# A change to a kernel

A Trainium2 kernel in raw Bass. Each change is traced through the code before it is run; then its result is given, and at the end why.

## The inputs

The reference program's inputs, by name, type and shape:

~~~text
x: float32 [16, 56, 256]
ctx_1024: float32 [16, 1500, 128]
mask_BxS2_bf1: bool [16, 1500]
L0_xattn_Wq: float32 [256, 2048]
L0_xattn_Wk: float32 [128, 1024]
L0_xattn_Wv: float32 [128, 1024]
L0_xattn_Wo: float32 [2048, 256]
L0_ffn_factors: float32 [8, 256, 256]
L0_ffn_bias: float32 [256]
L1_xattn_Wq: float32 [256, 2048]
L1_xattn_Wk: float32 [128, 2048]
L1_xattn_Wv: float32 [128, 2048]
L1_xattn_Wo: float32 [2048, 256]
L1_xattn_gq: float32 [128]
L1_xattn_gk: float32 [128]
L1_ffn_w_router: float32 [256, 16]
L1_ffn_we1: float32 [16, 256, 128]
L1_ffn_we3: float32 [16, 256, 128]
L1_ffn_we2: float32 [16, 128, 256]
L1_ffn_ws1: float32 [256, 512]
L1_ffn_ws3: float32 [256, 512]
L1_ffn_ws2: float32 [512, 256]
~~~

## The kernel

This version passes the check below. Parts that the changes do not touch are left out, as marked.

~~~python
import collections
import itertools
from collections import namedtuple
from contextlib import ExitStack
import concourse.bass as bass
from concourse import mybir
F32 = mybir.dt.float32
F32R = mybir.dt.float32r
BF16 = mybir.dt.bfloat16
U8 = mybir.dt.uint8
ALU = mybir.AluOpType
ACT = mybir.ActivationFunctionType
AX = mybir.AxisListType
B, QS, D = 16, 56, 256
S, C = 1500, 128
H, HD, G0 = 16, 128, 8
KT, NT = 125, 12
QW, HALF = H * QS, H * QS // 2
TT, NTT = 112, 8
KC = D // 128
# ... lines 21 to 28 left out
NG = 4
# ... lines 30 to 51 left out
def job_at(kind, b, i):
    return JOBS.index(Job(kind, b, i))
# ... lines 54 to 57 left out
ORDER = [("S", 0, 0), ("S", 0, 1), ("S", 1, 0), ("S", 1, 1), ("D", 0, 0), ("E", 0, 0), ("E", 0, 1)]
ORDER += [("S", t, half) for t in range(2, NT) for half in range(2)]
assert len(ORDER) % 3 == 0
def need(eng, sem, value):
    if isinstance(value, int) and value <= 0:
        return
    eng.wait_ge(sem, value)
def layer_norm_vector(dve, m, s):
# ... lines 66 to 68 left out
    for j in range(NTT):
        dve.bn_aggr(m.meanvar[:, j, :], m.stats[:, j, :]).then_inc(s.ln_aggr, 1)
    dve.wait_ge(s.ln_aggr, NTT)
    dve.tensor_scalar(m.vareps[:, :], m.meanvar[:, :, 1], LN_EPS, None, ALU.add).then_inc(s.ln_var, 1)
    dve.wait_ge(s.ln_std, 1)
    dve.reciprocal(m.rstd[:, :], m.std[:, :]).then_inc(s.ln_rstd, 1)
    dve.wait_ge(s.ln_rstd, 1)
    for j in range(NTT):
        dve.tensor_scalar(m.xn[:, j, :], m.x[:, j, :], m.meanvar[:, j, 0:1], m.rstd[:, j:j + 1],
                          ALU.subtract, ALU.mult).then_inc(s.xn, 1)
def layer_norm_scalar(act, m, s):
    act.wait_ge(s.ln_var, 1)
    act.activation(m.std[:, :], m.vareps[:, :], ACT.Sqrt).then_inc(s.ln_std, 1)
LN_SEMAPHORES = ["ln_stats", "ln_aggr", "ln_var", "ln_std", "ln_rstd", "xn"]
def semaphores(sem, tag, names):
# ... lines 84 to 91 stand in the diff
    PRE += [("T", 0, 0), ("T", 0, 1)] if h == NT + 2 else []
PRE_RING = [job for job in PRE if job[0] not in "MT"]
PRE_SIDE = [job for job in PRE if job[0] in "MT"]
NPRE = 5
def copied_by(job):
    kind, half, i = job
    return {"fold": "dve", "gram": "dve", "valid": "dve", "turn": "dve"}.get(kind) or ("dve" if half == 0 and i % 2 else "act")
# ... lines 99 to 106 stand in the diff
        bk = [ctx.enter_context(nc.psum_tensor(f"{tag}_bk{i}", [128, 512], F32)) for i in range(NPRE)]
        side = [ctx.enter_context(nc.psum_tensor(f"{tag}_side{i}", [128, 512], F32)) for i in range(3)]
# ... lines 109 to 115 stand in the diff
        stats, meanvar = sb("stats", [TT, NTT, 6], F32), sb("meanvar", [TT, NTT, 2], F32)
        vareps, std, rstd = sb("vareps", [TT, NTT], F32), sb("std", [TT, NTT], F32), sb("rstd", [TT, NTT], F32)
        msum = sb("msum", [KT, B], F32)
# ... lines 119 to 124 stand in the diff
        pair = lambda buf, i: buf[:, 2 * i:2 * i + 2, :, :].rearrange("p h k c -> p (h k c)")
        q_rows = lambda half, h: m.qs[:, 8 * half:8 * half + 8, h, :]
        q_first = m.qs[:, 0, :, :].rearrange("p h q -> p (h q)")
# ... lines 128 to 140 stand in the diff
            sp.dma_start(m.land[:, :], a.ctxT[:, 0, :]).then_inc(s.ld_land, 16)
# ... lines 142 to 148 stand in the diff
        def _(act):
            def root(half):
                four = slice(4 * half, 4 * half + 4)
                act.wait_ge(s.ln_var, half + 1)
                act.activation(std[:, four], vareps[:, four], ACT.Sqrt).then_inc(s.ln_std, 1)
# ... lines 154 to 162 stand in the diff
                    act.activation(m.chi0[:, :], m.land[:, :], ACT.Copy).then_inc(s.ctx_hi, 1)
                if job == ("q", 1, 0):
                    act.wait_ge(s.on_act, copied(("q", 0, 14)))
                    act.wait_ge(s.on_dve, copied(("q", 0, 15)))
                    act.activation(m.qhi0[:, :], q_first, ACT.Copy).then_inc(s.q_hi, 1)
                if job == ("q", 1, 5):
                    act.wait_ge(s.ld_nat, 16)
                    act.wait_ge(s.ready, PRE_RING.index(("turn", 1, 1)) + 1)
                    act.activation(m.xq[:, :, :].bitcast(F32R), nat[:, :, :], ACT.Copy).then_inc(s.nat_hi, 1)
                if kind == "fold":
                    act.wait_ge(s.ready, n)
                    act.activation(pair(fold_hi, i), bank[:, :], ACT.Copy, scale=SCALE).then_inc(s.f_hi, 1)
                elif kind == "gram":
                    act.wait_ge(s.ready, n)
                    act.activation(m.norm_hi[:, 512 * i:512 * i + 512], bank[:, :], ACT.Copy).then_inc(s.g_hi, 1)
                elif kind == "turn":
                    act.wait_ge(s.ready, n)
                    act.activation(xhi[:, i, half_of(half)], bank[:, 0:HALF], ACT.Copy).then_inc(s.x_hi, 1)
                elif kind == "q" and copied_by(job) == "act":
                    act.wait_ge(s.ready, n)
                    act.activation(q_rows(half, i), bank[:, 0:HALF].rearrange("p (b q) -> p b q", q=QS), ACT.Copy).then_inc(s.on_act, 1)
        @block.gpsimd
        def _(pool):
            for i in range(NLOW):
                pool.wait_ge(s.ctx_hi, 1)
                cols = slice(S // NLOW * i, S // NLOW * (i + 1))
                pool.tensor_tensor(m.clo0[:, cols], m.land[:, cols], m.chi0[:, cols].bitcast(F32), ALU.subtract).then_inc(s.ctx_lo, 1)
            pool.wait_ge(s.q_hi, 1)
            pool.tensor_tensor(m.qlo0[:, :], q_first, m.qhi0[:, :].bitcast(F32), ALU.subtract).then_inc(s.q_lo, 1)
        @block.vector
        def _(dve):
            def norm_sums(half):
                tiles = range(4 * half, 4 * half + 4)
                for j in tiles:
                    dve.bn_stats(stats[:, j, :], m.x[:, j, :]).then_inc(s.ln_stats, 1)
                for j in tiles:
                    dve.wait_ge(s.ln_stats, j + 1)
                    dve.bn_aggr(meanvar[:, j, :], stats[:, j, :]).then_inc(s.ln_aggr, 1)
                four = slice(4 * half, 4 * half + 4)
                dve.wait_ge(s.ln_aggr, 4 * half + 4)
                dve.tensor_scalar(vareps[:, four], meanvar[:, four, 1], LN_EPS, None, ALU.add).then_inc(s.ln_var, 1)
            def norm_rows(half):
                four = slice(4 * half, 4 * half + 4)
                dve.wait_ge(s.ln_std, half + 1)
# ... lines 207 to 215 stand in the diff
                bank, n = side_of(job), PRE_SIDE.index(job)
                dve.wait_ge(s.side_pe, n + 1)
                if kind == "M":
                    t, cols = i // 2, half_of(i % 2)
                    bias = m.mask_bias[:, 0, t:t + 1]
                    if t == 0:
                        dve.wait_ge(s.const, 5)
                        dve.tensor_scalar(m.top[:, cols], bank[0:KT, 0:HALF], bias, None, ALU.add).then_inc(s.side_dve, 1)
                    else:
                        dve.wait_ge(s.side_dve, n - 1)
                        dve.scalar_tensor_tensor(m.top[:, cols], bank[0:KT, 0:HALF], bias, m.top[:, cols], ALU.add, ALU.max).then_inc(s.side_dve, 1)
                else:
                    turned = bank[0:TT, 0:4 * KT].rearrange("p (j k) -> p j k", k=KT)
# ... lines 229 to 243 stand in the diff
            dve.memset(m.eps[:, :], RMS_EPS).then_inc(s.const, 1)
            for job in PRE:
                kind, half, i = job
                if kind in "MT":
# ... lines 248 to 271 stand in the diff
                if kind == "fold":
                    dve.wait_ge(s.f_hi, i + 1)
                    dve.scalar_tensor_tensor(pair(fold_lo, i), bank[:, :], SCALE, pair(fold_hi, i).bitcast(F32),
                                             ALU.mult, ALU.subtract).then_inc(s.on_dve, 1)
                elif kind == "gram":
                    dve.wait_ge(s.g_hi, i + 1)
                    cols = slice(512 * i, 512 * i + 512)
                    dve.tensor_tensor(m.norm_lo[:, cols], bank[:, :], m.norm_hi[:, cols].bitcast(F32),
                                      ALU.subtract).then_inc(s.on_dve, 1)
                elif kind == "valid":
                    dve.tensor_scalar(m.valid[:, :], bank[:, 0:B], 1.0, None, ALU.min).then_inc(s.on_dve, 1)
                elif kind == "turn":
                    dve.wait_ge(s.x_hi, 2 * half + i + 1)
                    dve.tensor_tensor(xlo[:, i, half_of(half)], bank[:, 0:HALF], xhi[:, i, half_of(half)].bitcast(F32),
                                      ALU.subtract).then_inc(s.on_dve, 1)
                else:
                    dve.tensor_copy(q_rows(half, i), bank[:, 0:HALF].rearrange("p (b q) -> p b q", q=QS)).then_inc(s.on_dve, 1)
        @block.tensor
        def _(pe):
            def side_job(job):
                kind, half, i = job
                bank, n = side_of(job), PRE_SIDE.index(job)
                need(pe, s.side_dve, n - 2)
                if kind == "M":
                    if i == 0:
                        pe.wait_ge(s.ctx_hi, 1)
                        pe.wait_ge(s.q_hi, 1)
                    t = i // 2
                    last = pe.matmul(bank[0:KT, 0:HALF], m.chi0[:, KT * t:KT * t + KT], m.qhi0[:, half_of(i % 2)], start=True, stop=True)
                else:
                    if i == 0:
                        pe.wait_ge(s.side_dve, 2 * NT)
                    for c in range(4):
                        j = 4 * i + c
                        last = pe.transpose(bank[0:TT, KT * c:KT * c + KT], m.top[:, TT * j:TT * j + TT], m.ident[0:KT, 0:KT])
                last.then_inc(s.side_pe, 1)
            for job in PRE:
                kind, half, i = job
                if kind in "MT":
                    side_job(job)
                    continue
                n = PRE_RING.index(job)
                bank = bk[n % NPRE]
                if n >= NPRE:
# ... lines 316 to 322 stand in the diff
                                         wkT0[:, h // 2, :], start=True, stop=True)
                elif kind == "gram":
                    pe.wait_ge(s.ld_w1, 16)
                    for c in range(4):
                        h = 4 * i + c
                        last = pe.matmul(bank[:, 128 * c:128 * c + 128], wkT1[:, h, :], wkT1[:, h, :], start=True, stop=True)
                elif kind == "valid":
                    pe.wait_ge(s.mcount, 2)
# ... lines 331 to 341 stand in the diff
                    for kc in range(KC):
                        pe.matmul(bank[:, 0:HALF], fold_lo[:, i, kc, :], xhi[:, kc, half_of(half)], start=kc == 0, stop=False)
                        pe.matmul(bank[:, 0:HALF], fold_hi[:, i, kc, :], xlo[:, kc, half_of(half)], start=False, stop=False)
                        last = pe.matmul(bank[:, 0:HALF], fold_hi[:, i, kc, :], xhi[:, kc, half_of(half)],
                                         start=False, stop=kc == KC - 1)
                last.then_inc(s.ready, 1)
# ... lines 348 to 354 left out
def first_attention(nc, m, a, tag, sem):
    s = semaphores(sem, tag, [
        "ld_land", "ld_nat0", "ld_nat1", "ctx_hi", "ctx_lo", "q_hi", "q_lo", "nat_hi", "xq", "shift",
# ... lines 358 to 360 left out
    with ExitStack() as ctx:
# ... lines 362 to 366 left out
        nat = [m.spare[0:KT, 0:NT * C].rearrange("p (t c) -> p t c", c=C), sb("nat1", [KT, NT, C], F32)]
        xq = m.xq
# ... lines 369 to 372 left out
        top, negmax = m.top, m.negmax
# ... lines 374 to 376 left out
        msq = sb("msq", [KT, NT, H], F32)
# ... lines 378 to 381 left out
        def bank_of(kind, t, half):
            return slots[:, ORDER.index((kind, t, half)) % 3, :]
        def wait_bank(pe, b, kind, t, half):
            at = ORDER.index((kind, t, half)) - 3
            while True:
# ... lines 387 to 393 left out
                if kind == "D" and b > 0:
# ... lines 395 to 402 left out
                eng.wait_ge(s.side_dve, number(n, "MTNA"))
        @block.sync
        def _(sp):
            def load_land(b):
                sp.wait_ge(s.ctx_lo, NLOW * (b - 1))
# ... lines 408 to 414 stand in the diff
                if b + 1 < B:
                    load_land(b + 1)
            sp.wait_ge(s.ctx_lo, NLOW * (B - 1))
            sp.dma_start(m.wvT[:, :, :], a.wvT0).then_inc(s.ld_wv, 16)
            sp.wait_ge(s.pv, NT * (B - 1))
# ... lines 420 to 422 left out
        def _(act):
            def high_parts(b):
                need(act, s.ld_land, 16 * (b - 1))
                if b >= 2:
                    act.wait_ge(s.scores, 2 * NT * (b - 1))
                    act.wait_ge(s.side_pe, last_of(b - 2, "NA") + 1)
                act.activation(chi[b % 2][:, :], land[:, :], ACT.Copy).then_inc(s.ctx_hi, 1)
                act.activation(qhi[b % 2][:, :], m.qs[:, b, :, :].rearrange("p h q -> p (h q)"), ACT.Copy).then_inc(s.q_hi, 1)
            def nat_high(b):
                act.wait_ge((s.ld_nat0, s.ld_nat1)[b % 2], 16 * ((b + 1) // 2))
                act.wait_ge(s.side_dve, number(last_of(b - 1, "NA"), "MTNA"))
                act.activation(xq[:, :, :].bitcast(F32R), nat[b % 2][:, :, :], ACT.Copy).then_inc(s.nat_hi, 1)
# ... lines 435 to 453 left out
                for i in range(2):
                    act.wait_ge(s.scores, 2 * (NT * b + t) + i + 1)
                    act.activation(P[t % NP][:, HALF * i:HALF * i + HALF], bank_of("S", t, i)[0:KT, 0:HALF], ACT.Exp,
                                   bias=m.mask_bias[:, b, t:t + 1]).then_inc(s.probs, 1)
            def values_out(b):
# ... lines 459 to 466 stand in the diff
                        high_parts(b + 2)
                    for tile in tile_ahead(1, b, t):
                        exp(*tile)
                    for n in STEP_JOBS[b, t]:
# ... lines 471 to 481 left out
        def _(pool):
            def context_low(b, i):
                pool.wait_ge(s.ctx_hi, b)
                cols = slice(S // NLOW * i, S // NLOW * (i + 1))
                pool.tensor_tensor(clo[b % 2][:, cols], land[:, cols], chi[b % 2][:, cols].bitcast(F32),
                                   ALU.subtract).then_inc(s.ctx_lo, 1)
            def query_low(b):
                pool.wait_ge(s.q_hi, b)
                if b >= 2:
                    pool.wait_ge(s.scores, 2 * NT * (b - 1))
                pool.tensor_tensor(qlo[b % 2][:, :], m.qs[:, b, :, :].rearrange("p h q -> p (h q)"),
                                   qhi[b % 2][:, :].bitcast(F32), ALU.subtract).then_inc(s.q_lo, 1)
# ... lines 494 to 518 left out
        def _(dve):
            def keep_max(n):
# ... lines 521 to 525 left out
                if t == 0:
                    dve.tensor_scalar(top[:, cols], bank, bias, None, ALU.add).then_inc(s.side_dve, 1)
                else:
                    dve.wait_ge(s.side_dve, number(job_at("M", b, JOBS[n].i - 2), "MTNA"))
                    dve.scalar_tensor_tensor(top[:, cols], bank, bias, top[:, cols], ALU.add, ALU.max).then_inc(s.side_dve, 1)
            def turn_max(n):
# ... lines 532 to 536 left out
                if i == 1:
                    dve.wait_ge(s.side_dve, number(n, "MTNA"))
                    need(dve, s.scores, 2 * NT * (b - 1))
                    dve.tensor_tensor(shift[b % 2][:, :].rearrange("p (j c) -> p j c", c=TT),
                                      negmax[:, :].unsqueeze(2).to_broadcast([TT, QBLK, TT]),
# ... lines 542 to 555 stand in the diff
                else:
                    need(dve, s.sum_act, at + 1 - NPROD_ACT)
                    to, t = prod_act[at % NPROD_ACT], i
                dve.wait_ge(s.side_pe, n + 1)
                bank = side[n % 3][0:KT, :].rearrange("p (h c) -> p h c", c=C)
                xt = xq[:, t, :].bitcast(F32)
                dve.tensor_tensor(to[:, :, :], bank, xt.unsqueeze(1).to_broadcast([KT, 4, C]),
                                  ALU.mult).then_inc(s.side_dve, 1)
# ... lines 564 to 580 left out
            def invert(b):
                dve.wait_ge(s.den, b + 1)
                dve.reciprocal(m.inv[0:QBLK, :], bank_of("D", 0, 0)[0:QBLK, 0:TT]).then_inc(s.inv, 1)
            def normalise(b):
                dve.wait_ge(s.o_raw, b + 1)
                o = m.qs[:, b, :, :].rearrange("p (a h) q -> p a (h q)", a=2)
                for half in range(2):
# ... lines 588 to 593 stand in the diff
                    if t == 0 and b > 0:
                        if b + 1 < B:
                            side_job(jobs[0])
                            jobs = jobs[1:]
                        invert(b - 1)
                        twice_less_high(b)
# ... lines 600 to 609 left out
        def _(pe):
            def scores_half(b, t, half):
                if half == 0 and t == 0:
                    need(pe, s.ctx_lo, NLOW * b)
                    need(pe, s.q_lo, b)
# ... lines 615 to 623 left out
            def values_half(b, t, half):
# ... lines 625 to 630 left out
                last = pe.matmul(psO[:, half, 0:HALF], nat[b % 2][:, t, :], P[t % NP][:, cols], start=t == 0, stop=t == NT - 1)
                if half == 1:
                    last.then_inc(s.pv, 1)
            def sums(b):
                pe.wait_ge(s.acc, (NT - 1) * (b + 1))
                wait_bank(pe, b + 1, "D", 0, 0)
                out = bank_of("D", 0, 0)
# ... lines 638 to 641 left out
            def spread(b):
                pe.wait_ge(s.inv, b + 1)
                for half in range(2):
                    wait_bank(pe, b + 1, "E", 0, half)
                    out = bank_of("E", 0, half)
                    for j in range(4):
                        last = pe.matmul(out[:, TT * j:TT * j + TT], m.ident[:, 4 * half + j:4 * half + j + 1].to_broadcast([128, 128]), m.inv[:, :],
                                         start=True, stop=True)
                    last.then_inc(s.spread, 1)
            def side_job(n):
# ... lines 652 to 655 left out
                if kind == "M":
                    t, half = i // 2, i % 2
                    if i == 0:
                        pe.wait_ge(s.ctx_hi, b)
                        pe.wait_ge(s.q_hi, b)
                    last = pe.matmul(bank[0:KT, 0:HALF], chi[b % 2][:, KT * t:KT * t + KT],
                                     qhi[b % 2][:, HALF * half:HALF * half + HALF], start=True, stop=True)
                elif kind == "T":
                    if i == 0:
                        side_done(pe, last_of(b - 1, "M"))
                    for c in range(4):
                        j = 4 * i + c
                        last = pe.transpose(bank[0:TT, KT * c:KT * c + KT], top[:, TT * j:TT * j + TT], m.ident[0:KT, 0:KT])
                elif kind == "V":
                    pe.wait_ge(s.ld_wv, 16)
                    pe.wait_ge(s.ld_wo, 16)
                    for c in range(2):
                        last = pe.matmul(bank[:, D * c:D * c + D], m.wvT[:, i, :], m.vo[:, 2 * i + c, :], start=True, stop=True)
# ... lines 674 to 702 left out
def second_attention(nc, m, a, tag, sem):
    s = semaphores(sem, tag, [
        "ld_land", "ld_nat0", "ld_nat1", "ctx_hi", "ctx_lo", "q_hi", "q_lo", "scores", "scaled", "probs", "pv", "acc",
        "den", "inv", "o_raw", "o_done", "fold_pe", "fold_act", "fold_dve", "y_pe", "y_act"])
    LAG, NP = 2, 3
    with ExitStack() as ctx:
# ... lines 709 to 713 left out
        nat = [m.nat0, sb("nat1", [KT, NT, C], F32)]
# ... lines 715 to 727 left out
        def _(sp):
            def load_land(b):
                need(sp, s.ctx_lo, b)
                sp.dma_start(land[:, :], a.ctxT[:, bass.ds(b, 1), :]).then_inc(s.ld_land, 16)
            def load_nat(b, par):
                need(sp, s.pv, NT * (b - 1))
                sp.dma_start(nat[par][:, :, :], a.ctxN[bass.ds(b, 1), :, :, :]).then_inc((s.ld_nat0, s.ld_nat1)[par], 16)
# ... lines 735 to 742 left out
        def _(act):
            def high_parts(b, par):
                need(act, s.ld_land, 16 * b)
                need(act, s.scores, NT * (b - 1))
                act.activation(chi[par][:, :], land[:, :], ACT.Copy).then_inc(s.ctx_hi, 1)
                act.activation(qhi[par][:, :], m.qs[:, bass.ds(b, 1), :, :].rearrange("p o h q -> p (o h q)"),
                               ACT.Copy).then_inc(s.q_hi, 1)
# ... lines 750 to 761 left out
            def body(b, par, nxt, nxt2):
                for t in range(NT):
                    if b == 0 and t == 3:
                        high_parts(1, 1)
                    if t == NT - LAG and nxt2:
                        high_parts(b + 2, par)
# ... lines 768 to 773 left out
            high_parts(0, 0)
# ... lines 775 to 780 left out
            act.wait_ge(s.ctx_lo, B)
            for i in range(KC):
# ... lines 783 to 785 left out
        def _(pool):
            def low_parts(b, par):
                pool.wait_ge(s.ctx_hi, b + 1)
                pool.tensor_tensor(clo[par][:, :], land[:, :], chi[par][:, :].bitcast(F32), ALU.subtract).then_inc(s.ctx_lo, 1)
# ... lines 790 to 806 left out
        def _(dve):
            def scale_scores(b, par, t):
# ... lines 809 to 812 left out
                dve.tensor_tensor(scaled[t % 2][:, :].rearrange("p (a h q) -> p a h q", a=2, q=QS), src,
                                  rk.to_broadcast([KT, 2, H // 2, QS]), ALU.mult).then_inc(s.scaled, 1)
            def query_low(b, par):
                dve.wait_ge(s.q_hi, b + 1)
                dve.tensor_tensor(qlo[par][:, :], m.qs[:, bass.ds(b, 1), :, :].rearrange("p o h q -> p (o h q)"),
                                  qhi[par][:, :].bitcast(F32), ALU.subtract).then_inc(s.q_lo, 1)
# ... lines 819 to 823 left out
            def normalise(b):
                dve.wait_ge(s.o_raw, b + 1)
                o = m.qs[:, bass.ds(b, 1), :, :].rearrange("p o (a h) q -> p (o a) (h q)", a=2)
                for half in range(2):
                    dve.wait_ge(s.inv, 2 * b + half + 1)
                    dve.tensor_tensor(o[:, half, :], inv[:, half, :], o[:, half, :], ALU.mult).then_inc(s.o_done, 1)
# ... lines 830 to 854 left out
        def _(pe):
            def scores_half(b, par, t, half):
                if half == 0:
                    if t == 0:
                        pe.wait_ge(s.ctx_lo, b + 1)
                        pe.wait_ge(s.q_lo, b + 1)
# ... lines 861 to 869 left out
            def values_half(b, par, t, half):
# ... lines 871 to 879 left out
                last = pe.matmul(psO[:, half, 0:HALF], nat[par][:, t, :], P[t % NP][:, cols], start=t == 0, stop=t == NT - 1)
# ... lines 881 to 902 left out
            def fold(i):
# ... lines 904 to 906 left out
                for c in range(2):
                    last = pe.matmul(fold_bank(i)[:, D * c:D * c + D], m.wvT1[:, 2 * i + c, :], m.vo[:, 2 * i + c, :], start=True, stop=True)
                last.then_inc(s.fold_pe, 1)
            def values_fold(i, heads):
                for h in heads:
                    last = pe.matmul(slots[:, 0, i, 0:HALF], m.vo[:, h, 128 * i:128 * i + 128], m.qs[:, 0:8, h, :], start=h == 0, stop=h == H - 1)
                return last
            for i in range(5):
                fold(i)
# ... lines 916 to 918 left out
            for i in range(5, 8):
                fold(i)
# ... lines 921 to 925 left out
            values_fold(0, range(4, H)).then_inc(s.y_pe, 1)
            values_fold(1, range(H)).then_inc(s.y_pe, 1)
MID = [("y", 0, 0), ("y", 0, 1), ("y", 1, 0), ("o", 0, 0), ("o", 0, 1), ("ya", 1, 1)]
MID += [("t1", 0, 0), ("t1", 0, 1), ("f", 0, 0), ("f", 0, 1), ("y", 1, 1), ("t2", 0, 0), ("t2", 0, 1), ("o", 1, 0), ("o", 1, 1)]
for h in range(H + 1):
    MID += [("q", 0, h)] if h < H else []
# ... lines 932 to 934 left out
for h in range(H + 6):
    MID += [("q", 1, h)] if h < H else []
    MID += [("ms", 1, h - 1)] if 1 <= h <= H else []
    MID += [("r", 0, h - 5)] if 5 <= h < H + 5 else []
    MID += [("k", 0, h - 6)] if h >= 6 else []
for h in range(H + 1):
    MID += [("r", 1, h)] if h < H else []
# ... lines 942 to 945 left out
def taken(job):
    return sum(TAKEN_BY[j[0]] == TAKEN_BY[job[0]] for j in RING[:RING.index(job) + 1])
def layer_norm_half_vector(dve, m, s, half):
# ... lines 949 to 951 left out
    for j in tiles:
        dve.wait_ge(s.ln_stats, j + 1)
        dve.bn_aggr(m.meanvar[:, j, :], m.stats[:, j, :]).then_inc(s.ln_aggr, 1)
    four = slice(4 * half, 4 * half + 4)
    dve.wait_ge(s.ln_aggr, 4 * half + 4)
    dve.tensor_scalar(m.vareps[:, four], m.meanvar[:, four, 1], LN_EPS, None, ALU.add).then_inc(s.ln_var, 1)
    dve.wait_ge(s.ln_std, half + 1)
    dve.reciprocal(m.rstd[:, four], m.std[:, four]).then_inc(s.ln_rstd, 1)
    dve.wait_ge(s.ln_rstd, half + 1)
    for j in tiles:
        dve.tensor_scalar(m.xn[:, j, :], m.x[:, j, :], m.meanvar[:, j, 0:1], m.rstd[:, j:j + 1],
                          ALU.subtract, ALU.mult).then_inc(s.xn, 1)
# ... lines 964 to 967 left out
def between_layers(nc, m, a, tag, sem):
    s1 = semaphores(sem, tag + "1", LN_SEMAPHORES)
    s2 = semaphores(sem, tag + "2", LN_SEMAPHORES)
    s = semaphores(sem, tag, ["ld_fac", "ld_bias", "ld_wq", "ld_wk", "ld_g", "ld_next", "ready", "on_act", "on_dve", "fac", "gain",
                 "zero", "ident_r", "bias", "rk_std", "rk_inv", "sq", "ms", "std", "rinv", "r_hi", "r_lo", "qn"])
    with ExitStack() as ctx:
# ... lines 974 to 976 left out
        fac = sb("fac", [128, KC, RANK, D], F32)
        fsum = sb("fsum", [128, KC, D], F32)
        bias = sb("bias", [TT, D], F32)
# ... lines 980 to 995 left out
        def _(sp):
            sp.dma_start(fac[:, :, :, :], a.factors).then_inc(s.ld_fac, 16)
            sp.dma_start(bias[:, :], a.bias.to_broadcast([TT, D])).then_inc(s.ld_bias, 16)
            sp.dma_start(gains[:, :], a.gains).then_inc(s.ld_g, 16)
            sp.dma_start(wq[:, :, :], a.wq1).then_inc(s.ld_wq, 16)
# ... lines 1001 to 1004 left out
            sp.wait_ge(s.ready, RING.index(("y", 1, 1)) + 1)
# ... lines 1006 to 1008 left out
        def _(pool):
# ... lines 1010 to 1013 left out
            for half in range(2):
                pool.wait_ge(s1.xn, 4 * half + 4)
                four = m.x[:, 4 * half:4 * half + 4, :]
                pool.tensor_tensor(four, four, bias[:, :].unsqueeze(1).to_broadcast([TT, 4, D]), ALU.add).then_inc(s.bias, 1)
        @block.scalar
        def _(act):
            def root(half):
                act.wait_ge(s.ms, H * half + H)
                act.activation(std[half][:, :], bk[7][0:H, 0:HALF], ACT.Sqrt, bias=m.eps[0:H, 0:1], scale=1.0 / HD).then_inc(s.std, 1)
            def round_inverse(half):
                act.wait_ge(s.rinv, half + 1)
                act.wait_ge(s.zero, 4)
                act.activation(rhi[half][0:H, :], rinv[half][:, :], ACT.Copy).then_inc(s.r_hi, 1)
            act.activation(ident_r[:, :], m.ident[:, :], ACT.Copy).then_inc(s.ident_r, 1)
            for job in MID:
# ... lines 1029 to 1045 left out
                act.wait_ge(s.ready, RING.index(job) + 1)
                if kind == "y":
                    act.activation(yT[:, i, cols], bank[:, 0:HALF], ACT.Copy).then_inc(s.on_act, 1)
                elif kind in ("t1", "t2"):
                    act.activation(m.xnT[:, i, cols], bank[:, 0:HALF], ACT.Copy).then_inc(s.on_act, 1)
                elif kind == "q":
                    need(act, s.ms, H * half + i - 1)
                    act.activation(sq[i % 2][:, :], bank[:, 0:HALF], ACT.Square).then_inc(s.sq, 1)
                    act.activation(qs_of(half, i), wide(bank), ACT.Copy).then_inc(s.on_act, 1)
                else:
                    act.activation(qs_of(half, i), wide(bank), ACT.Copy).then_inc(s.on_act, 1)
        @block.vector
        def _(dve):
            def invert(half):
# ... lines 1060 to 1063 left out
                dve.tensor_tensor(rlo[half][0:H, :], rinv[half][:, :], rhi[half][0:H, :].bitcast(F32), ALU.subtract).then_inc(s.r_lo, 1)
# ... lines 1065 to 1067 left out
            dve.tensor_scalar(gain[:, :], gains[:, 0:1], gains[:, 1:2], SCALE, ALU.mult, ALU.mult).then_inc(s.gain, 1)
            for job in RING:
# ... lines 1070 to 1079 left out
                dve.wait_ge(s.ready, RING.index(job) + 1)
                if kind == "o":
                    two = m.x[:, 4 * half + 2 * i:4 * half + 2 * i + 2, :]
                    dve.tensor_tensor(two, bank[0:TT, :].rearrange("p (j d) -> p j d", d=D), two, ALU.add).then_inc(s.on_dve, 1)
                    if i == 1:
                        dve.wait_ge(s.on_dve, taken(job))
                        layer_norm_half_vector(dve, m, s1, half)
                elif kind == "f":
                    dve.wait_ge(s.bias, half + 1)
                    two = m.x[:, 4 * half + 2 * i:4 * half + 2 * i + 2, :]
                    dve.scalar_tensor_tensor(two, bank[0:TT, :].rearrange("p (j d) -> p j d", d=D), float(RANK) ** -0.5, two,
                                             ALU.mult, ALU.add).then_inc(s.on_dve, 1)
                    if i == 1:
                        dve.wait_ge(s.on_dve, taken(job))
                        dve.wait_ge(s1.xn, 4 * half + 4)
                        layer_norm_half_vector(dve, m, s2, half)
                else:
                    need(dve, s.ready, RING.index(("k", half, i - 2)) + 1 if i >= 2 else 0)
                    if half == 1 and i < 2:
                        dve.wait_ge(s.ready, RING.index(("k", 0, H - 2 + i)) + 1)
                    dve.wait_ge(s.on_act, taken(("q", half, i)))
                    dve.scalar_tensor_tensor(qn[i % 2][:, :].rearrange("p (b q) -> p b q", q=QS), wide(bank), gain[:, 0:1],
                                             qs_of(half, i), ALU.mult, ALU.mult).then_inc(s.on_dve, 1)
# ... lines 1103 to 1105 left out
        def _(pe):
            for job in MID:
                kind, half, i = job
                cols = slice(HALF * half, HALF * half + HALF)
                if kind == "ms":
                    pe.wait_ge(s.sq, H * half + i + 1)
                    if half == 1 and i == 0:
                        pe.wait_ge(s.std, 1)
                    pe.matmul(bk[7][:, 0:HALF], m.row_of[:, 127 - i:255 - i], sq[i % 2][:, :], start=i == 0, stop=i == H - 1).then_inc(s.ms, 1)
# ... lines 1115 to 1117 left out
                if n >= NRING and job != ("y", 1, 1):
                    old = RING[n - NRING]
                    pe.wait_ge(s.on_act if TAKEN_BY[old[0]] == "act" else s.on_dve, taken(old))
# ... lines 1121 to 1126 left out
                elif kind == "o":
                    pe.wait_ge(s.on_act, taken(("y", half, 1)))
# ... lines 1129 to 1131 left out
                elif kind in ("t1", "t2"):
                    pe.wait_ge((s1 if kind == "t1" else s2).xn, 4 * half + 4)
# ... lines 1134 to 1136 left out
                elif kind == "f":
                    pe.wait_ge(s.on_act, taken(("t1", half, 1)))
# ... lines 1139 to 1144 left out
                elif kind == "q":
                    pe.wait_ge(s.on_act, taken(("t2", half, 1)))
                    if half == 0 and i == 0:
                        pe.wait_ge(s.ld_wq, 16)
# ... lines 1149 to 1157 left out
                else:
                    pe.wait_ge(s.on_dve, taken(("r", half, i)))
                    pe.wait_ge(s.ld_wk, 16)
                    last = pe.matmul(bank[:, 0:HALF], wkT[:, i, :], qn[i % 2][:, :], start=True, stop=True)
                last.then_inc(s.ready, 1)
# ... lines 1163 to 1172 left out
    return next(g for g, (units, half) in enumerate(GROUPS) if u in units)
# ... lines 1174 to 1177 left out
def after_attention(nc, m, a, out, tag, sem):
    s = semaphores(sem, tag, LN_SEMAPHORES + ["ld_r", "ld_e", "pad", "o_pe", "o_dve", "y_pe", "y_act", "t_pe", "t_act", "x_hi", "x_lo",
                 "route", "logit", "exp", "best", "rest", "rt", "cw", "w_hi", "w_lo", "h1", "h3", "silu", "hid", "h_hi", "h_lo", "y", "add", "st_out"])
    with ExitStack() as ctx:
# ... lines 1182 to 1191 left out
        top = sb("top", [TT, NTT], F32)
# ... lines 1193 to 1229 left out
        def _(act):
# ... lines 1231 to 1235 left out
            def tokens_high(half):
                for kc in range(KC):
                    n = 2 * half + kc
                    act.wait_ge(s.t_pe, n + 1)
                    act.activation(m.xnT[:, kc, half_of(half)], bank_t(n)[:, 0:HALF], ACT.Copy).then_inc(s.t_act, 1)
                act.wait_ge(s.t_act, 2 * half + 2)
                act.activation(xhi[:, :, half_of(half)], m.xnT[:, :, half_of(half)], ACT.Copy).then_inc(s.x_hi, 1)
# ... lines 1243 to 1282 left out
        def _(pool):
            def weights_low(e):
# ... lines 1285 to 1287 left out
                pool.tensor_tensor(wlo[e % NW][:, :], we[e % NWE][:, :], whi[e % NW][:, :].bitcast(F32), ALU.subtract).then_inc(s.w_lo, 1)
            def tokens_low(half):
                pool.wait_ge(s.x_hi, half + 1)
                pool.tensor_tensor(xlo[:, :, half_of(half)], m.xnT[:, :, half_of(half)], xhi[:, :, half_of(half)].bitcast(F32),
                                   ALU.subtract).then_inc(s.x_lo, 1)
# ... lines 1293 to 1301 left out
        def _(dve):
            def rows_in(half):
                for i in range(2 * half, 2 * half + 2):
                    dve.wait_ge(s.o_pe, i + 1)
                    two = m.x[:, 2 * i:2 * i + 2, :]
                    dve.tensor_tensor(two, bank_o(i)[0:TT, :].rearrange("p (j d) -> p j d", d=D), two, ALU.add).then_inc(s.o_dve, 1)
                dve.wait_ge(s.o_dve, 2 * half + 2)
            def hidden(u):
# ... lines 1310 to 1312 left out
                dve.tensor_tensor(hid[u % NHID][:, :], bank_h3(u)[:, 0:HALF], silu[u % 2][:, :], ALU.mult).then_inc(s.hid, 1)
            def hidden_low(u):
# ... lines 1315 to 1317 left out
                dve.tensor_tensor(hlo[u % NPART][:, :], hid[u % NHID][:, :], hhi[u % NPART][:, :].bitcast(F32),
                                  ALU.subtract).then_inc(s.h_lo, 1)
            def add_rows(g, i):
# ... lines 1321 to 1324 left out
                for j in range(2 * i, 2 * i + 2):
                    weight = 1.0 / (TOPK + 1.0) if e < SHARED else cw[:, 4 * half + j, e - SHARED:e - SHARED + 1]
                    row = m.x[:, 4 * half + j, :]
                    dve.scalar_tensor_tensor(row, bank_out(half, j), weight, row, ALU.mult, ALU.add).then_inc(s.add, 1)
            def norm_sums(half):
                tiles = range(4 * half, 4 * half + 4)
                for j in tiles:
                    dve.bn_stats(m.stats[:, j, :], m.x[:, j, :]).then_inc(s.ln_stats, 1)
                for j in tiles:
                    dve.wait_ge(s.ln_stats, j + 1)
                    dve.bn_aggr(m.meanvar[:, j, :], m.stats[:, j, :]).then_inc(s.ln_aggr, 1)
                four = slice(4 * half, 4 * half + 4)
                dve.wait_ge(s.ln_aggr, 4 * half + 4)
                dve.tensor_scalar(m.vareps[:, four], m.meanvar[:, four, 1], LN_EPS, None, ALU.add).then_inc(s.ln_var, 1)
            def norm_rows(half):
                four = slice(4 * half, 4 * half + 4)
                dve.wait_ge(s.ln_std, half + 1)
                dve.reciprocal(m.rstd[:, four], m.std[:, four]).then_inc(s.ln_rstd, 1)
                dve.wait_ge(s.ln_rstd, half + 1)
                for j in range(4 * half, 4 * half + 4):
                    dve.tensor_scalar(m.xn[:, j, :], m.x[:, j, :], m.meanvar[:, j, 0:1], m.rstd[:, j:j + 1],
                                      ALU.subtract, ALU.mult).then_inc(s.xn, 1)
            def logits():
# ... lines 1348 to 1351 left out
                dve.tensor_tensor(lsub[:, :, :], lg, lmax[:, :].unsqueeze(2).to_broadcast([TT, NTT, E]),
                                  ALU.subtract).then_inc(s.logit, 1)
# ... lines 1354 to 1363 left out
            def weights():
                dve.wait_ge(s.rest, NTT)
                dve.tensor_tensor(sel[:, :, :], ex[:, :, 0:E], rest[:, :, 0:E], ALU.subtract).then_inc(s.rt, 1)
                dve.wait_ge(s.rt, 1)
                dve.tensor_reduce(top[:, :], sel[:, :, :], AX.X, ALU.add).then_inc(s.rt, 1)
                dve.wait_ge(s.rt, 2)
                dve.reciprocal(rtop[:, :], top[:, :]).then_inc(s.rt, 1)
                dve.wait_ge(s.rt, 3)
                dve.scalar_tensor_tensor(cw[:, :, :], sel[:, :, :], TOPK / (TOPK + 1.0),
                                         rtop[:, :].unsqueeze(2).to_broadcast([TT, NTT, E]), ALU.mult, ALU.mult).then_inc(s.cw, 1)
# ... lines 1374 to 1410 left out
        def _(pe):
# ... lines 1412 to 1443 left out
            for kind, i in SEQ:
# ... lines 1445 to 1461 left out
                elif kind == "t":
                    half, kc = i // 2, i % 2
# ... lines 1464 to 1480 left out
def build(nc, a, out):
    with ExitStack() as ctx:
        sb = lambda n, sh, dt: ctx.enter_context(nc.sbuf_tensor(n, sh, dt))
        sem = lambda n: ctx.enter_context(nc.semaphore(n))
# ... lines 1485 to 1487 left out
        m.ident = sb("ident", [128, 128], F32)
# ... lines 1489 to 1501 left out
        m.spare = kept.enter_context(nc.sbuf_tensor("spare", [128, H * D], F32))
# ... lines 1503 to 1519 left out
        with ExitStack() as early:
            m.wvT1 = early.enter_context(nc.sbuf_tensor("wvT1", [HD, H, C], F32))
            m.nat0 = early.enter_context(nc.sbuf_tensor("nat0", [KT, NT, C], F32))
# ... lines 1523 to 1566 left out
~~~

## The check

Each version is built for the chip and then run in the instruction-level simulator with its race detector on. The run must end, and the outputs must be finite and agree with the reference within bounds. A version can fail by a data race, a semaphore race, a deadlock, NaN or inf, wrong values, a read of memory that it has not written, or a refusal by the build. The simulator fills memory that was never written with NaN and refuses most reads of bytes that still belong to an earlier tile.

## Change 1, to the kernel above

~~~diff
--- before.py
+++ after.py
@@ -84,8 +84,8 @@
     return namedtuple("Semaphores", names)(*[sem(f"{tag}_{n}") for n in names])
 class Buffers:
     pass
-PRE = [("fold", 0, i) for i in range(8)] + [("gram", 0, g) for g in range(NG)] + [("valid", 0, 0), ("turn", 0, 0), ("turn", 0, 1)]
-PRE += [("q", 0, h) for h in range(4)] + [("turn", 1, 0), ("turn", 1, 1)] + [("q", 0, h) for h in range(4, H)]
+PRE = [("fold", 0, i) for i in range(8)] + [("turn", half, kc) for half in range(2) for kc in range(KC)]
+PRE += [("gram", 0, g) for g in range(NG)] + [("valid", 0, 0)] + [("q", 0, h) for h in range(H)]
 for h in range(H):
     PRE += [("q", 1, h)]
     PRE += [("M", 0, 2 * (h - 2)), ("M", 0, 2 * (h - 2) + 1)] if 2 <= h < 2 + NT else []
@@ -99,8 +99,8 @@
 def copied(job):
     return sum(copied_by(j) == copied_by(job) for j in PRE_RING[:PRE_RING.index(job) + 1])
 def before_attention(nc, m, a, tag, sem):
-    s = semaphores(sem, tag, LN_SEMAPHORES + ["ld_x", "ld_mask", "ld_const", "ld_w0", "ld_w1", "ld_land", "ld_nat", "const", "ready",
-                 "on_act", "on_dve", "f_hi", "g_hi", "x_hi", "mcount", "ctx_hi", "q_hi", "ctx_lo", "q_lo", "nat_hi", "xq",
+    s = semaphores(sem, tag, LN_SEMAPHORES + ["ld_x", "ld_mask", "ld_const", "ld_ident", "ld_w0", "ld_wq0", "ld_wq1", "ld_wq2", "ld_wq3", "ld_w1", "ld_land", "ld_nat", "const", "ready",
+                 "on_act", "on_dve", "f_hi", "g_hi", "x_hi", "mcount", "ctx_hi", "q_hi", "ctx_lo", "q_lo", "nat_hi",
                  "side_pe", "side_dve", "shift"])
     with ExitStack() as ctx:
         sb = lambda n, sh, dt: ctx.enter_context(nc.sbuf_tensor(f"{tag}_{n}", sh, dt))
@@ -109,7 +109,9 @@
         wqT = m.spare[:, :].rearrange("p (h d) -> p h d", d=D)
         wkT0 = m.land[:, 0:G0 * C].rearrange("p (g c) -> p g c", c=C)
         nat = m.spare[0:KT, 0:NT * C].rearrange("p (t c) -> p t c", c=C)
-        xn = m.xq[0:TT, :, :].rearrange("p (j a) c -> p j (a c)", a=2)
+        xn_most = m.xq[0:TT, :, :].rearrange("p (j a) c -> p j (a c)", a=2)
+        xn_rest = m.top[0:TT, 0:2 * D].rearrange("p (j d) -> p j d", d=D)
+        xn = lambda j: xn_most[:, j, :] if j < 6 else xn_rest[:, j - 6, :]
         wkT1 = sb("wkT1", [HD, H, C], F32)
         fold_hi, fold_lo = sb("fold_hi", [128, H, KC, C], F32R), sb("fold_lo", [128, H, KC, C], F32R)
         xhi, xlo = sb("xhi", [128, KC, QW], F32R), sb("xlo", [128, KC, QW], F32R)
@@ -119,6 +121,7 @@
         masku = sb("masku", [KT, B, NT], U8)
         maskf = sb("maskf", [KT, B, NT], F32)
         block = ctx.enter_context(nc.Block())
+        ld_wq = (s.ld_wq0, s.ld_wq1, s.ld_wq2, s.ld_wq3)
         bank_of = lambda job: bk[PRE_RING.index(job) % NPRE]
         side_of = lambda job: side[PRE_SIDE.index(job) % 3]
         half_of = lambda half: slice(HALF * half, HALF * half + HALF)
@@ -128,13 +131,12 @@
         @block.sync
         def _(sp):
             sp.dma_start(wkT0[:, :, :], a.wkT0).then_inc(s.ld_w0, 16)
-            sp.dma_start(wqT[:, 0:4, :], a.wqT0[:, 0:4, :]).then_inc(s.ld_w0, 16)
+            sp.dma_start(wqT[:, 0:4, :], a.wqT0[:, 0:4, :]).then_inc(ld_wq[0], 16)
             sp.dma_start(m.x[:, :, :], a.x).then_inc(s.ld_x, 16)
             for i in range(1, 4):
-                sp.wait_ge(s.ld_w0, 16 * i + 16)
-                sp.dma_start(wqT[:, 4 * i:4 * i + 4, :], a.wqT0[:, 4 * i:4 * i + 4, :]).then_inc(s.ld_w0, 16)
+                sp.dma_start(wqT[:, 4 * i:4 * i + 4, :], a.wqT0[:, 4 * i:4 * i + 4, :]).then_inc(ld_wq[i], 16)
+            sp.dma_start(m.ident[:, :], a.ident).then_inc(s.ld_ident, 16)
             sp.dma_start(wkT1[:, :, :], a.wkT1).then_inc(s.ld_w1, 16)
-            sp.dma_start(m.ident[:, :], a.ident).then_inc(s.ld_const, 16)
             sp.dma_start(masku[:, :, :], a.mask_cols).then_inc(s.ld_mask, 16)
             sp.dma_start(m.row_of[:, :], a.row_of).then_inc(s.ld_const, 16)
             sp.wait_ge(s.ready, 8)
@@ -142,7 +144,7 @@
             sp.dma_start(nat[:, :, :], a.ctxN[0, :, :, :]).then_inc(s.ld_nat, 16)
             sp.wait_ge(s.ctx_lo, NLOW)
             sp.dma_start(m.land[:, :], a.ctxT[:, 1, :]).then_inc(s.ld_land, 16)
-            sp.wait_ge(s.ld_const, 32)
+            sp.wait_ge(s.ld_const, 16)
             sp.wait_ge(s.ld_nat, 16)
             sp.wait_ge(s.ld_land, 32)
         @block.scalar
@@ -154,9 +156,9 @@
             for job in PRE_RING:
                 kind, half, i = job
                 bank, n = bank_of(job), PRE_RING.index(job) + 1
-                if job == ("gram", 0, 0):
+                if job == ("fold", 0, 4):
                     root(0)
-                if job == ("q", 0, 0):
+                if job == ("fold", 0, 6):
                     root(1)
                 if job == ("q", 0, 6):
                     act.wait_ge(s.ld_land, 16)
@@ -207,9 +209,7 @@
                 dve.reciprocal(rstd[:, four], std[:, four]).then_inc(s.ln_rstd, 1)
                 dve.wait_ge(s.ln_rstd, half + 1)
                 for j in range(4 * half, 4 * half + 4):
-                    if j >= 6:
-                        dve.wait_ge(s.ready, PRE_RING.index(("turn", 0, 1)) + 1)
-                    dve.tensor_scalar(xn[:, j % 6, :], m.x[:, j, :], meanvar[:, j, 0:1], rstd[:, j:j + 1],
+                    dve.tensor_scalar(xn(j), m.x[:, j, :], meanvar[:, j, 0:1], rstd[:, j:j + 1],
                                       ALU.subtract, ALU.mult).then_inc(s.xn, 1)
             def side_job(job):
                 kind, half, i = job
@@ -229,15 +229,11 @@
                     dve.tensor_reduce(m.negmax[:, 4 * i:4 * i + 4], turned, AX.X, ALU.max, negate=True).then_inc(s.side_dve, 1)
             def make_shift():
                 dve.wait_ge(s.side_dve, len(PRE_SIDE))
-                dve.wait_ge(s.ld_const, 32)
+                dve.wait_ge(s.ld_ident, 16)
                 dve.tensor_tensor(m.shift0[:, :].rearrange("p (j c) -> p j c", c=TT),
                                   m.negmax[:, :].unsqueeze(2).to_broadcast([TT, QBLK, TT]),
                                   m.ident[0:TT, 0:TT].unsqueeze(1).to_broadcast([TT, QBLK, TT]),
                                   ALU.mult).then_inc(s.shift, 1)
-            def twice_less_high():
-                dve.wait_ge(s.nat_hi, 1)
-                dve.scalar_tensor_tensor(m.xq[:, :, :], nat[:, :, :], 2.0, m.xq[:, :, :],
-                                         ALU.mult, ALU.subtract).then_inc(s.xq, 1)
             dve.memset(m.ones[:, :], 1.0).then_inc(s.const, 1)
             dve.memset(m.ones_r[:, :].bitcast(F32), 1.0).then_inc(s.const, 1)
             dve.memset(m.inv[:, :], 0.0).then_inc(s.const, 1)
@@ -248,24 +244,23 @@
                     side_job(job)
                     if job == PRE_SIDE[-1]:
                         make_shift()
-                        twice_less_high()
                     continue
                 bank, n = bank_of(job), PRE_RING.index(job) + 1
-                if job == ("fold", 0, 4):
+                if job == ("fold", 0, 3):
                     dve.wait_ge(s.ld_x, 16)
                     norm_sums(0)
-                if job == ("gram", 0, 0):
+                if job == ("fold", 0, 4):
                     norm_rows(0)
+                if job == ("fold", 0, 5):
+                    norm_sums(1)
+                if job == ("fold", 0, 6):
+                    norm_rows(1)
                 if job == ("gram", 0, 1):
                     dve.wait_ge(s.ld_mask, 16)
                     dve.tensor_scalar(m.mask_bias[:, :, :], masku[:, :, :], MASKED, -MASKED, ALU.mult, ALU.add).then_inc(s.const, 1)
                     dve.tensor_copy(maskf[:, :, :], masku[:, :, :]).then_inc(s.mcount, 1)
                     dve.wait_ge(s.mcount, 1)
                     dve.tensor_reduce(msum[:, :], maskf[:, :, :], AX.X, ALU.add).then_inc(s.mcount, 1)
-                if job == ("turn", 0, 0):
-                    norm_sums(1)
-                if job == ("q", 0, 0):
-                    norm_rows(1)
                 if copied_by(job) != "dve":
                     continue
                 dve.wait_ge(s.ready, n)
@@ -316,7 +311,8 @@
                     old = PRE_RING[n - NPRE]
                     pe.wait_ge(s.on_act if copied_by(old) == "act" else s.on_dve, copied(old))
                 if kind == "fold":
-                    pe.wait_ge(s.ld_w0, 16 * (i // 2) + 32)
+                    pe.wait_ge(s.ld_w0, 16)
+                    pe.wait_ge(ld_wq[i // 2], 16)
                     for c in range(4):
                         h, kc = 2 * i + c // 2, c % 2
                         last = pe.matmul(bank[:, 128 * c:128 * c + 128], wqT[:, h, 128 * kc:128 * kc + 128],
@@ -331,11 +327,11 @@
                     pe.wait_ge(s.const, 1)
                     last = pe.matmul(bank[:, 0:B], m.ones[0:KT, :], msum[:, :], start=True, stop=True)
                 elif kind == "turn":
-                    pe.wait_ge(s.ld_const, 32)
+                    pe.wait_ge(s.ld_ident, 16)
                     pe.wait_ge(s.xn, 4 * half + 4)
                     for c in range(4):
                         j = 4 * half + c
-                        last = pe.transpose(bank[:, TT * c:TT * c + TT], xn[:, j % 6, 128 * i:128 * i + 128], m.ident[0:TT, 0:TT])
+                        last = pe.transpose(bank[:, TT * c:TT * c + TT], xn(j)[:, 128 * i:128 * i + 128], m.ident[0:TT, 0:TT])
                 else:
                     if i == 0:
                         pe.wait_ge(s.on_dve, copied(("turn", half, 1)))
@@ -408,7 +404,7 @@
                 sp.dma_start(land[:, :], a.ctxT[:, b, :]).then_inc(s.ld_land, 16)
             def load_nat(b):
                 need(sp, s.pv, NT * (b - 1))
-                need(sp, s.xq, b - 2)
+                need(sp, s.xq, b - 1)
                 sp.dma_start(nat[b % 2][:, :, :], a.ctxN[b, :, :, :]).then_inc((s.ld_nat0, s.ld_nat1)[b % 2], 16)
             for b in range(1, B):
                 load_nat(b)
@@ -459,8 +455,8 @@
                 act.wait_ge(s.pv, NT * b + NT)
                 dst = m.qs[:, b, :, :].rearrange("p (a h) q -> p a (h q)", a=2)
                 act.activation(dst, psO[:, :, 0:HALF], ACT.Copy, scale=m.valid[:, b:b + 1]).then_inc(s.o_raw, 1)
+            high_parts(1)
             exp(0, 0)
-            high_parts(1)
             for b in range(B):
                 for t in range(NT):
                     if t == NT - 1 and b + 2 < B:
@@ -542,14 +538,14 @@
                                       m.ident[0:TT, 0:TT].unsqueeze(1).to_broadcast([TT, QBLK, TT]),
                                       ALU.mult).then_inc(s.shift, 1)
             def twice_less_high(b):
-                dve.wait_ge(s.nat_hi, b)
+                need(dve, s.nat_hi, b)
                 dve.scalar_tensor_tensor(xq[:, :, :].bitcast(F32), nat[b % 2][:, :, :], 2.0, xq[:, :, :].bitcast(F32),
                                          ALU.mult, ALU.subtract).then_inc(s.xq, 1)
             def multiply(n):
                 kind, b, i = JOBS[n]
                 at = number(n, kind) - 1
                 if n == first_of(b, "N"):
-                    need(dve, s.xq, b)
+                    dve.wait_ge(s.xq, b + 1)
                 if kind == "N":
                     need(dve, s.sum_dve, at + 1 - NPROD)
                     to, t = prod[at % NPROD], i // DVE_G
@@ -588,6 +584,7 @@
                     dve.wait_ge(s.spread, 2 * b + half + 1)
                     dve.tensor_tensor(o[:, half, :], bank_of("E", 0, half)[:, 0:HALF], o[:, half, :],
                                       ALU.mult).then_inc(s.o_done, 1)
+            twice_less_high(0)
             for b in range(B):
                 for t in range(NT):
                     jobs = STEP_JOBS[b, t]
~~~

### Trace

1. Hunks in order.
- `PRE`: ring order becomes fold 0-7, four turns, gram 0-3, valid, q(0,0..15), then q(1,·). Side jobs are unchanged.
- Semaphores: `ld_ident` and `ld_wq0..3` are added; `xq` is dropped in `before_attention`.
- `xn` becomes a function over `m.xq` (tiles 0-5) and `m.top` (tiles 6, 7).
- sync: the chained `ld_w0` waits go, and ident gets its own semaphore.
- scalar: `root(0)` and `root(1)` move to folds 4 and 6.
- vector: `norm_sums`/`norm_rows` move to folds 3-6, the `ready` wait for j >= 6 goes, and `twice_less_high` leaves the first phase.
- tensor: fold and turn waits are renamed.
- first attention: `load_nat` waits xq at b-1, `high_parts(1)` precedes `exp(0, 0)`, `twice_less_high(0)` is added ahead of the loop, and `multiply` waits xq at b+1.

2. Weight loads. Fold i reads heads 2i and 2i+1; slice 4k..4k+3 signals `ld_wq[k]`, and the reader waits `ld_wq[i // 2]`. Fold 0 uses k=0, fold 5 (heads 10, 11) uses k=2, fold 7 (heads 14, 15) uses k=3. `wkT0` alone now raises `ld_w0` to 16. The Trainium skill's DMA page warns that two transfers in flight on one semaphore can mix their partial increments; here each slice has its own counter and a full 16 is awaited, so dropping the serialising wait exposes nothing. `ld_const` now gets only row_of, and 16 is its new total; `turn` and `make_shift` both use `ld_ident` at 16.

3. Ring indices. Folds 0-7, turns 8-11, gram 12-15, valid 16, q(0,0) at 17, q(1,0) at 33; bank is n % 5. `sp.wait_ge(s.ready, 8)` still means all folds are done, so reloading `m.land` (wkT0) and `m.spare` (wqT) stays behind their readers. For turn(0,0), n=8, old is fold 3 and the wait is on_dve >= 4. Valid, n=16, waits for turn(1,1), on_dve >= 12. q(0,0), n=17, waits for gram 0, on_dve >= 13. In each the DVE copy itself waited `f_hi`, `x_hi` or `g_hi`, so the ScalarE read of that bank is also finished.

4. Could moving the norms cycle? DVE: folds 0-2, `norm_sums(0)`, fold 3, `norm_rows(0)` (ln_std 1). ScalarE: folds 0-3, then `root(0)` on ln_var 1. PE folds 0-4 need no bank release, so ready reaches 5; DVE folds 0-2 need only f_hi 1-3, hence ln_var comes. DVE then does fold 4, `norm_sums(1)`, fold 5 and `norm_rows(1)`. ScalarE does folds 4 and 5 (ready 6, and PE fold 5 needs on_dve 1), then `root(1)` on ln_var 2. Both handshakes complete, and PE reaches the turns with xn rising to 4, then 8.

5. Same-engine reads in the norms. The Trainium skill's VectorE page says the drain does not make a same-engine read-after-write safe. `norm_sums` waits ln_stats j+1 and ln_aggr 4*half+4, and `norm_rows` waits ln_std then ln_rstd half+1. For half 1 the counts continue from 4 and 1: ln_aggr 8, ln_var 2, ln_rstd 2. Placing `norm_sums(1)` after fold 4 alters none of these counts.

6. `xn(j)` bytes. `xn_most` is 12 × 128 floats viewed as six rows of 256, so j=0..5 fits. `xn_rest` uses columns 0:512 of `top`, which is read up to column 112*7+112 = 896 and written on KT=125 partitions; 112 rows fit. Tiles 6 and 7 no longer overwrite tiles 0 and 1, so the removed `ready` wait has no hazard left to guard. Both writer and transposes use `xn(j)`, and the reader waits xn 4*half+4.

7. Does M overwrite `top` while a turn reads it? The first M write of `m.top` follows q(1,2) on DVE. Earlier in DVE's stream, turn(1,1) waited ready >= 12, which PE raises on that turn's last transpose. The read precedes the overwrite. For `m.xq`, the ScalarE overwrite at q(1,5) waits `ready` at index 11 + 1 = 12 as well as ld_nat.

8. Remaining first-phase consumers. PE q(half,0) waits on_dve for turn(half,1): 10 for half 0 and 12 for half 1, covering folds too. mcount reaches 2 at DVE's gram 1, before valid. const still totals 5 (four memsets plus mask_bias) and M t=0 waits 5. T transposes use ident, which PE already awaited at turn(0,0).

9. Removed wait: nat_hi in the first phase has no waiter any more. Is the ScalarE rounding into `xq` finished before `twice_less_high(0)` reads it? That read is in the next function, past the end of this Block. qlo0 crosses the same boundary: first attention has `need(pe, s.q_lo, b)`, empty at b=0, and nothing in the first phase waits `q_lo` at all. The boundary is therefore the ordering for that operand, and the new read depends on the same boundary. The Block's exit code itself is not printed.

10. xq counting. `twice_less_high(0)`: `need(dve, s.nat_hi, 0)` returns, and xq becomes 1. For b=1 it waits nat_hi 1 and makes xq 2; for b=15 it makes 16. `multiply` at first N waits b+1: 1, 2, 16, each already issued on DVE. `load_nat(2)` reuses nat[0] and waits xq >= 1, meaning batch 0's read is done; b=3 waits 2; b=15 waits 14, batch 13's. Keeping b-2 would have been short by one, and the diff changed it. `nat_high(1)` overwrites xq after the last N or A of batch 0, whose first N waited xq 1.

11. Operand legality of the moved op: output and third input use `.bitcast(F32)` on xq, nat[0] is F32 on the same KT partitions, everything is in SBUF and starts at partition 0. nat[0] is `m.spare`, filled under ld_nat 16, which sync awaited before leaving the first phase.

12. `high_parts(1)` before `exp(0, 0)`: at b=1 the land wait is 0 and the b >= 2 waits are skipped. Land holds ctxT 1, with sync having waited ld_land 32. chi[1] and qhi[1] are not inputs of batch 0 scores, and `exp(0, 0)` waits scores from PE, which need nothing from this copy. No cycle forms. Four net semaphores and no new buffers make capacity a minor matter.

13. Weighing. No counted wait is short and no engine cycle appears. The riskiest new access is tiles 6 and 7 in `m.top`, closed by DVE's `dve.wait_ge(s.ready, n)` at turn(1,1) before the first M write. The next is the cross-block read of xq, ordered by the Block boundary. The version is expected to pass.

Verdict before the run: it passes the check (chance of passing: 88 in 100).

### Result

The version passed the check.

## Why change 1 passed

A near version failed with a semaphore race:

~~~text
SemaphoreRace: PE (I-378) waits for semaphore $109 pre_ld_w0 >= 32, which can be met by SP (I-52) (incremented it to 16), SP (I-53) (incremented it to 32) and also by SP (I-56) (incremented it to 64), SP (I-57) (incremented it to 80): on hardware the wait may pass after either.
~~~

From that version to this one:

~~~diff
--- before.py
+++ after.py
@@ -100,5 +100,5 @@
     return sum(copied_by(j) == copied_by(job) for j in PRE_RING[:PRE_RING.index(job) + 1])
 def before_attention(nc, m, a, tag, sem):
-    s = semaphores(sem, tag, LN_SEMAPHORES + ["ld_x", "ld_mask", "ld_const", "ld_w0", "ld_w1", "ld_land", "ld_nat", "const", "ready",
+    s = semaphores(sem, tag, LN_SEMAPHORES + ["ld_x", "ld_mask", "ld_const", "ld_ident", "ld_w0", "ld_wq0", "ld_wq1", "ld_wq2", "ld_wq3", "ld_w1", "ld_land", "ld_nat", "const", "ready",
                  "on_act", "on_dve", "f_hi", "g_hi", "x_hi", "mcount", "ctx_hi", "q_hi", "ctx_lo", "q_lo", "nat_hi",
                  "side_pe", "side_dve", "shift"])
@@ -122,4 +122,5 @@
         maskf = sb("maskf", [KT, B, NT], F32)
         block = ctx.enter_context(nc.Block())
+        ld_wq = (s.ld_wq0, s.ld_wq1, s.ld_wq2, s.ld_wq3)
         bank_of = lambda job: bk[PRE_RING.index(job) % NPRE]
         side_of = lambda job: side[PRE_SIDE.index(job) % 3]
@@ -131,9 +132,9 @@
         def _(sp):
             sp.dma_start(wkT0[:, :, :], a.wkT0).then_inc(s.ld_w0, 16)
-            sp.dma_start(wqT[:, 0:4, :], a.wqT0[:, 0:4, :]).then_inc(s.ld_w0, 16)
+            sp.dma_start(wqT[:, 0:4, :], a.wqT0[:, 0:4, :]).then_inc(ld_wq[0], 16)
             sp.dma_start(m.x[:, :, :], a.x).then_inc(s.ld_x, 16)
             for i in range(1, 4):
-                sp.dma_start(wqT[:, 4 * i:4 * i + 4, :], a.wqT0[:, 4 * i:4 * i + 4, :]).then_inc(s.ld_w0, 16)
-            sp.dma_start(m.ident[:, :], a.ident).then_inc(s.ld_const, 16)
+                sp.dma_start(wqT[:, 4 * i:4 * i + 4, :], a.wqT0[:, 4 * i:4 * i + 4, :]).then_inc(ld_wq[i], 16)
+            sp.dma_start(m.ident[:, :], a.ident).then_inc(s.ld_ident, 16)
             sp.dma_start(wkT1[:, :, :], a.wkT1).then_inc(s.ld_w1, 16)
             sp.dma_start(masku[:, :, :], a.mask_cols).then_inc(s.ld_mask, 16)
@@ -144,5 +145,5 @@
             sp.wait_ge(s.ctx_lo, NLOW)
             sp.dma_start(m.land[:, :], a.ctxT[:, 1, :]).then_inc(s.ld_land, 16)
-            sp.wait_ge(s.ld_const, 32)
+            sp.wait_ge(s.ld_const, 16)
             sp.wait_ge(s.ld_nat, 16)
             sp.wait_ge(s.ld_land, 32)
@@ -229,5 +230,5 @@
             def make_shift():
                 dve.wait_ge(s.side_dve, len(PRE_SIDE))
-                dve.wait_ge(s.ld_const, 32)
+                dve.wait_ge(s.ld_ident, 16)
                 dve.tensor_tensor(m.shift0[:, :].rearrange("p (j c) -> p j c", c=TT),
                                   m.negmax[:, :].unsqueeze(2).to_broadcast([TT, QBLK, TT]),
@@ -311,5 +312,6 @@
                     pe.wait_ge(s.on_act if copied_by(old) == "act" else s.on_dve, copied(old))
                 if kind == "fold":
-                    pe.wait_ge(s.ld_w0, 16 * (i // 2) + 32)
+                    pe.wait_ge(s.ld_w0, 16)
+                    pe.wait_ge(ld_wq[i // 2], 16)
                     for c in range(4):
                         h, kc = 2 * i + c // 2, c % 2
@@ -326,5 +328,5 @@
                     last = pe.matmul(bank[:, 0:B], m.ones[0:KT, :], msum[:, :], start=True, stop=True)
                 elif kind == "turn":
-                    pe.wait_ge(s.ld_const, 16)
+                    pe.wait_ge(s.ld_ident, 16)
                     pe.wait_ge(s.xn, 4 * half + 4)
                     for c in range(4):
~~~

The change drops `sp.wait_ge(s.ld_w0, 16 * i + 16)`, which let each later slice of `wqT` start only after the earlier loads had landed. All five weight loads may then be in flight together. What keeps this right is one counter per slice: `.then_inc(ld_wq[i], 16)` on the load, and `pe.wait_ge(s.ld_w0, 16)` plus `pe.wait_ge(ld_wq[i // 2], 16)` on the fold. Each counter has one 16-increment behind it, so only the wanted load can meet the wait.

The near version also had no serialising wait, but kept one counter: every slice did `.then_inc(s.ld_w0, 16)` and fold 0 waited `16 * (i // 2) + 32`, that is 32. The message names that wait: PE on `pre_ld_w0 >= 32`, met by I-52 and I-53, likely `wkT0` and slice 0, or by I-56 and I-57, two of the later slices. The rule comes from the message; the Trainium skill's DMA page agrees, since two transfers in flight on one semaphore can fill each other's count.

The same edit gave ident `ld_ident`. In the near version ident and row_of shared `ld_const`, and `turn` waited `pe.wait_ge(s.ld_const, 16)`, a similar ambiguity that its message does not name.

The trace in hindsight. The forecast was right. Step 2 decided it: it paired each slice with its own counter, awaited at a full 16, and named the shared-semaphore hazard that the near run then showed. Recounting gives turns at ring indices 8 to 11, gram 12 to 15, valid 16, q(0,0) 17, q(1,0) 33; on_dve 12 at turn(1,1) and 13 at gram 0; xq 1, 2 and 16. These agree with the trace. Step 9 rested on the Block's exit, which is not printed; the simulator pass settles that doubt for the checker only. On a chip: not run.

To carry over. When a wait that serialised loads on one semaphore is removed, check that each load now in flight has its own semaphore, or that every increment which a wait on a shared one does not count is ordered after that wait or after the increments it counts, and that every reader is ordered after each load it reads, as here by a wait, its own or another engine's, for that load's full 16.
